# A change to a kernel

A Trainium2 kernel in raw Bass. Each change is traced through the code before it is run; then its result is given, and at the end why.

## The inputs

From the reference program:

~~~python
kernel_name = 'mk_flamingo_gated_d4_seqx_r8_2cd954'
~~~

The reference program's inputs, by name, type and shape:

~~~text
x: float32 [32, 64, 256]
ctx_2048: float32 [32, 64, 256]
mask_BxS2_bk0: bool [32, 64]
g_xattn: float32 [4]
g_ffn: float32 [4]
L0_ffn_gate_w: float32 [8, 256]
L0_ffn_w1: float32 [8, 256, 176]
L0_ffn_w3: float32 [8, 256, 176]
L0_ffn_w2: float32 [8, 176, 256]
L0_ffn_sw1: float32 [256, 352]
L0_ffn_sw3: float32 [256, 352]
L0_ffn_sw2: float32 [352, 256]
L1_xattn_Wq: float32 [256, 256]
L1_xattn_Wg: float32 [256, 256]
L1_xattn_bg: float32 [256]
L1_xattn_Wkv: float32 [512, 256]
L1_xattn_Wo: float32 [256, 256]
L1_ffn_router_w: float32 [8, 256]
L1_ffn_gate_w: float32 [8, 512, 256]
L1_ffn_up_w: float32 [8, 512, 256]
L1_ffn_down_w: float32 [8, 256, 512]
L2_xattn_Wq: float32 [256, 256]
L2_xattn_Wk: float32 [64, 256]
L2_xattn_Wv: float32 [64, 256]
L2_xattn_Wfc: float32 [256, 256]
L2_xattn_bfc: float32 [256]
L2_ffn_W1: float32 [7, 256, 256]
L2_ffn_Wg: float32 [7, 256, 256]
L2_ffn_W2: float32 [7, 256, 256]
L2_ffn_Ws1: float32 [256, 256]
L2_ffn_Wsg: float32 [256, 256]
L2_ffn_Ws2: float32 [256, 256]
L2_ffn_gate_w: float32 [256, 7]
L2_ffn_gate_b: float32 [7]
L2_ffn_biases: float32 [7]
L3_xattn_decay: float32 []
L3_xattn_W_in: float32 [256, 256]
L3_xattn_b_in: float32 [256]
L3_xattn_W_out: float32 [256, 256]
L3_xattn_b_out: float32 [256]
L3_xattn_gamma: float32 [256]
L3_xattn_beta: float32 [256]
L3_ffn_w1: float32 [1024, 256]
L3_ffn_w2: float32 [256, 1024]
~~~

## The kernel

This version passes the check below. Parts that the changes do not touch are left out, as marked.

~~~python
from contextlib import ExitStack
import numpy as np
import concourse.bass as bass
from concourse import mybir
ACT = mybir.ActivationFunctionType
ALU = mybir.AluOpType
AX = mybir.AxisListType
F32 = mybir.dt.float32
F32R = mybir.dt.float32r
BF16 = mybir.dt.bfloat16
U8 = mybir.dt.uint8
ds = bass.ds
P = 128
D = 256
# ... lines 15 to 17 left out
TILES = TOK // P
BT = 4
BLK = BT * P
BLOCKS = TILES // BT
LN_EPS = 1e-5
# ... lines 23 to 28 left out
SYNC, GPSIMD, SCALAR, VECTOR, TENSOR = range(5)
WORK = 19600
L1_RAW = 14000
# ... lines 32 to 35 left out
def build_program(nc, io):
    ctx = ExitStack()
    with ctx:
# ... lines 39 to 44 left out
        X = sb("resid", [P, TILES, D])
# ... lines 46 to 48 left out
        neg_half = sb("neg_half", [P, TILES])
        magic = sb("magic", [P, 1])
        gates = sb("gates", [P, 8])
        xn = sb("xn", [P, BT, D])
        ln_stat = sb("ln_stat", [P, TILES, 6])
        ln_mv = sb("ln_mv", [P, TILES, 2])
        ln_ve = sb("ln_ve", [P, TILES])
        ln_rstd = sb("ln_rstd", [P, TILES])
# ... lines 57 to 60 left out
        work = sb("work", [P, WORK])
        raw = sb("raw", [P, RAW])
# ... lines 63 to 68 left out
        bank = [ctx.enter_context(nc.psum_tensor(f"bank{i}", [P, 512], F32)) for i in range(8)]
# ... lines 70 to 87 left out
        def flat(ap):
            return ap.rearrange("p a b -> p (a b)")
        def x_tile(t):
            return flat(X[:, ds(t, 1), :])
# ... lines 92 to 95 left out
        def hold(eng, s, value):
            eng.wait_ge(s, value)
            eng.sem_inc(passed, 1)
        def linker(eng, s, base=0):
            count = [0]
            def link(ins):
                ins.then_inc(s, 1)
                count[0] += 1
                eng.wait_ge(s, base + count[0])
            link.count = count
            return link
        weight = Names()
        weight.loaded, weight.turned, weight.ready = sems("weight", "loaded turned ready")
        weight_counts = [(0, 0, 0)]
# ... lines 110 to 114 left out
        x_loaded, small_loaded = sems("x_loaded", "0 1 2 3"), sem("small_loaded")
        mask_in = sb("mask_in", [P, TILES, P], U8)
        const_set, gates_set, ident_set = sem("const_set"), sem("gates_set"), sem("ident_set")
# ... lines 118 to 138 left out
            dve.wait_ge(gates_set, 1)
# ... lines 140 to 171 stand in the diff
                    dve.tensor_tensor(flat(xlo[:, c:c + 1, ds(i * BLK, BLK)]), bank[at + c][:, :],
# ... lines 173 to 181 left out
            def scalar(act, i, at=0):
                for c in range(DC):
# ... lines 184 to 190 stand in the diff
        scan.loaded, scan.masks, scan.keep, scan.chain = sems("scan", "loaded masks keep chain")
        scan.strip = sb("scan_strip", [P, 2 * BATCH - 2])
        scan.totals = sb("scan_totals", [1, BATCH])
# ... lines 194 to 200 stand in the diff
            of_half = lay(2)
            def sync(sp):
                sp.dma_start(decay, io["L3_xattn_decay"].partition_broadcast(P)).then_inc(scan.loaded, 16)
            def gpsimd(pool):
                pool.memset(of_row, 0.0).then_inc(scan.masks, 1)
                for h in range(2):
                    pool.wait_ge(scan.masks, 1 + h)
                    pool.affine_select(out=of_row, in_=of_row, compare_op=ALU.not_equal, fill=1.0,
                                       base=1 - SEQ * (h + 1), pattern=[[1, SEQ]], channel_multiplier=1).then_inc(scan.masks, 1)
# ... lines 210 to 237 stand in the diff
        RING_LOADS = 16 * TILES // RING
        def inside(t):
            return not isinstance(t, int) or 0 <= t < TILES
# ... lines 241 to 248 left out
        def layer0_attention(before, done):
# ... lines 250 to 271 left out
            def gpsimd(pool):
# ... lines 273 to 275 left out
                pool.affine_select(out=same3, in_=same3, compare_op=ALU.is_ge, fill=0.0, base=0,
                                   pattern=[[-SEQ, 2], [0, SEQ]], channel_multiplier=1).then_inc(s.same, 1)
# ... lines 278 to 284 stand in the diff
                        if k == 0:
                            hold(pool, s.ctx, i * 16 + 16)
                        if not isinstance(i, int) or i:
# ... lines 288 to 295 stand in the diff
                    act.wait_ge(s.score_ps, t - 1)
                act.activation(flat(inT[:, k % 2]), IN[k % 2][:, :], ACT.Copy).then_inc(s.inT, 1)
# ... lines 298 to 310 left out
                over_tiles(act, step)
# ... lines 312 to 332 stand in the diff
                    if inside(t + 2):
# ... lines 334 to 391 left out
        def make_router(name, use, lay, scratch, lead, experts, top, gate, w_rows, dram_w, dram_b=None, dram_bias=None):
# ... lines 393 to 455 left out
            def tensor_turn(pe, i):
                hold(pe, r.logitsT, first_block + i + 1)
                for k in range(BT):
                    tp = pe.transpose(bank[5][:, k * E:(k + 1) * E], logitsT[0:E, k * P:(k + 1) * P], ident[0:E, 0:E])
                tp.then_inc(r.turned_ps, 1)
# ... lines 461 to 468 left out
            def scalar_last(act):
                act.wait_ge(r.soft, use + 1)
                act.activation(prob, r.logits, ACT.Exp).then_inc(r.exp, 1)
# ... lines 472 to 474 left out
            def vector_lead(dve):
                links.append(linker(dve, r.chain, chain0))
                if lead:
                    links[0](dve.tensor_scalar(flat(r.shares[:, 0:lead, :]), ones[:, 0:lead * TILES], gate, None, ALU.mult))
# ... lines 479 to 521 left out
        def make_entry(norm, router, quant=None):
# ... lines 523 to 529 stand in the diff
                        if quant:
                            quant.vector(dve, norm, i, through[i % 2])
                    if i:
                        norm.vector_rest(dve, i - 1, (i - 1) % 2 * DC)
            def gpsimd(pool):
                norm.gpsimd_stats(pool)
            def scalar(act):
                for i in range(BLOCKS + 2):
                    if i < BLOCKS:
                        norm.scalar(act, i, i % 2 * DC)
                        if quant:
                            quant.scalar(act, i)
                    if i >= 2:
                        router.scalar_keep(act, i - 2)
                    if 1 <= i <= BLOCKS:
                        router.scalar_logits(act, i - 1)
            def tensor(pe):
                for i in range(BLOCKS + 2):
# ... lines 548 to 553 left out
                    if 1 <= i <= BLOCKS:
                        router.tensor_logits(pe, norm, i - 1)
# ... lines 556 to 563 stand in the diff
            per = 1 + max(e for pieces in outputs for e, _, _ in pieces)
# ... lines 565 to 570 stand in the diff
                s.raw, s.raw_free, s.zeroed, s.whi, s.wlo, s.w_free, s.up1, s.up2, s.silu, s.hid, s.ahi, s.alo,
                s.down, s.shares, s.acc
            ) = gated_sems
            NC = len(chunks)
            UNITS = BLOCKS * NC
            ACCS = BLOCKS * per
            NL = load.count
            width = up_width
# ... lines 579 to 586 stand in the diff
                return w[:, slot, at:at + chunks[q][1]]
            def down_w(w, slot, q, p0, n):
                at = 2 * DC * width + q * D
# ... lines 590 to 598 stand in the diff
                group(0)
                with sp.Fori(0, looped) as i:
                    group(i + 1)
# ... lines 602 to 612 stand in the diff
                                       ALU.subtract).then_inc(s.wlo, 1)
# ... lines 614 to 643 left out
            def scalar(act):
                split_high(act, 0, 0)
                entry.scalar(act)
                scalar_group(act, 0, 0, True, routing=True)
                over_groups(act, lambda n, slot, more: scalar_group(act, n, slot, more))
            def vector_group(dve, n, slot, routing=False):
# ... lines 650 to 652 left out
                for u in range(UNITS):
                    U = was.units + n * UNITS + u
# ... lines 655 to 659 left out
                    dve.wait_ge(s.ahi, U + 1)
                    dve.tensor_tensor(alo[0:m, u % 2, :], act32[0:m, u % 2, :], ahi[0:m, u % 2, :].bitcast(F32),
# ... lines 662 to 669 stand in the diff
                b, q = divmod(u, NC)
# ... lines 671 to 673 left out
            def add_output(dve, n, slot, b, e, U):
                Y = was.accs + (n * BLOCKS + b) * per + e
# ... lines 676 to 678 left out
                for k in range(BT):
                    t = b * BT + k
# ... lines 681 to 689 stand in the diff
                if was.groups == 0:
                    dve.sem_inc(s.hid, 2)
# ... lines 692 to 753 left out
        def layer0_experts(before, done):
            EXPERTS, HALF = 8, P // 2
# ... lines 756 to 777 left out
            load.count = 12
# ... lines 779 to 785 stand in the diff
# ... lines 786 to 840 left out
            def scalar(act):
# ... lines 842 to 847 left out
                def step(t, k):
# ... lines 849 to 854 left out
                    if inside(t):
# ... lines 856 to 861 left out
# ... lines 862 to 875 stand in the diff
# ... lines 876 to 888 left out
                    if inside(t - 1):
# ... lines 890 to 898 left out
                        dve.tensor_tensor(attended[:, 1 - j, :].rearrange("p (h e) -> p h e", h=HEADS), scaled[:, 1 - j, :].rearrange("p (h e) -> p h e", h=HEADS),
                                          per_den[:, 1 - j, :].unsqueeze(2).to_broadcast([P, HEADS, HD]), ALU.mult).then_inc(s.att, 1)
# ... lines 901 to 906 stand in the diff
                hold(pe, norm.xn, norm.first * BT + t + 1)
# ... lines 908 to 1008 left out
            def scalar(act, i):
                act.wait_ge(n.tp, n.first + i + 1)
                for c in range(DC):
                    act.activation(dst[:, c, i * BLK:(i + 1) * BLK], bank[6 + c][:, :], ACT.Copy, bias=-MAGIC).then_inc(n.turned, 1)
# ... lines 1013 to 1017 left out
        def layer1_experts(before, done):
            E, I = 8, 512
            IC = I // P
            AHEAD, PEAK_AHEAD, SHIFT_AHEAD = 6, 5, 1
            RING = 8
            RELUS = 4
# ... lines 1024 to 1027 left out
            MAT = I * D // P
# ... lines 1029 to 1053 left out
            turn = bank[4][:, :]
            w_turn = bank[5][:, :].bitcast(BF16)
            totals = bank[5][:, 0:3]
            CHAIN = 7
            units = E * TILES
            after = whole_used
            after.tern_signal = s.tern
            after.raw, after.size, after.total, after.chain, after.tern = E * 48, E * 3, E, 2 + E * CHAIN, E * 3 + 3
# ... lines 1062 to 1078 stand in the diff
                        n = 2 * i + slot
                        sp.wait_ge(s.size, n * 3)
# ... lines 1081 to 1092 left out
            def vector_scale(dve, n, slot, op):
# ... lines 1094 to 1109 left out
                else:
                    share = router.shares[:, n, :] if isinstance(n, int) else flat(router.shares[:, ds(n, 1), :])
                    ins = dve.scalar_tensor_tensor(out_factor[:, slot, :], factor, of_down, share, ALU.mult, ALU.mult)
# ... lines 1113 to 1124 left out
            def tensor_turn(pe, n, m):
                hold(pe, s.tern, n * 3 + m + 4)
                hold(pe, s.w, n * 3 + m + 1)
                rows, cols = (DC, IC) if m == DOWN else (IC, DC)
                for c in range(cols):
                    for a in range(rows):
                        at = (c * rows + a) * P
                        tp = pe.transpose(w_turn[:, at:at + P], tern[:, m, (a * cols + c) * P:(a * cols + c + 1) * P], identb[:, :])
                tp.then_inc(s.w_tp, 1)
# ... lines 1134 to 1147 left out
            def scalar_back(act, n, t):
                act.wait_ge(s.turned, n * TILES + t + 3)
                act.activation(wholeT[:, t % 2, :], turn, ACT.Copy, bias=-MAGIC).then_inc(s.wholeT, 1)
# ... lines 1151 to 1172 left out
            def vector_back(dve, n, t):
                U = n * TILES + t
                dve.wait_ge(s.down, U + 1)
# ... lines 1176 to 1181 stand in the diff
                    for c in range(DC):
                        mm = pe.matmul(bank[2 * m + t % 2][:, :], xqT[:, c, t * P:(t + 1) * P], up_w[:, slot, m, c, :],
                                       start=c == 0, stop=c == DC - 1)
                mm.then_inc(s.up, 1)
# ... lines 1186 to 1207 left out
            def gpsimd(pool):
# ... lines 1209 to 1214 left out
                def step(n, slot, more):
                    for t in range(TILES):
                        if t + AHEAD < TILES or more:
                            gpsimd_prod(pool, *following(n, t, slot, AHEAD)[0:2])
                        if t < 9 and t % 3 == 0 and more:
# ... lines 1220 to 1232 stand in the diff
                for t in range(AHEAD):
# ... lines 1234 to 1247 left out
                over_experts(act, step)
# ... lines 1249 to 1273 stand in the diff
                        vector_peak(dve, 0, t - (AHEAD - PEAK_AHEAD))
                for t in range(1, PEAK_AHEAD, 2):
# ... lines 1276 to 1281 stand in the diff
                            vector_once(dve, *following(n, t, slot, AHEAD)[0:2])
# ... lines 1283 to 1296 left out
            def tensor(pe):
# ... lines 1298 to 1301 left out
                pe.wait_ge(router.kept, router.all_kept)
                tensor_total(pe, 0)
# ... lines 1304 to 1312 stand in the diff
                        if t == TOTAL_AT and another(n):
# ... lines 1314 to 1328 left out
        def layer2_attention(before, done):
            HEADS, GROUPS, HD = 32, 8, 8
            GD = GROUPS * HD
            PAIRS = HEADS // GROUPS // 2
# ... lines 1333 to 1336 left out
            SLOTS = 2 * QB
            ROUND = SLOTS * PAIRS
# ... lines 1339 to 1366 left out
            def inside(i, x, units):
                return not isinstance(i, int) or 0 <= x < units
# ... lines 1369 to 1446 left out
            def scalar(act):
# ... lines 1448 to 1464 left out
                def step(i, x):
# ... lines 1466 to 1474 left out
                    if 1 <= x % PART <= 4 and inside(i, x + PART, UNITS):
# ... lines 1476 to 1486 stand in the diff
                    rows = slice(half * SEQ, (half + 1) * SEQ)
# ... lines 1488 to 1494 stand in the diff
                    if x % PART == 0 and inside(i, x + PART, UNITS):
                        for e in range(PT):
                            vector_norm(dve, (nth(i, x, PART) + 1) * PT + e, (x // PART + 1) % 2 * PT + e)
                    if inside(i, x, UNITS):
                        U = i * ROUND + x
# ... lines 1500 to 1516 left out
                    if x % 4 == 1 and inside(i, x - 9, UNITS):
                        t = nth(i, x - 9, TILE_U)
# ... lines 1519 to 1524 stand in the diff
                    hold(pe, s.qT, h)
# ... lines 1526 to 1634 left out
        def make_whole_weights():
            w = Names()
            I = 1024
            IC = I // P
            MAT = I * D // P
# ... lines 1640 to 1650 left out
            was = whole_used
# ... lines 1652 to 1658 stand in the diff
            def scalar_sizes(act):
                act.wait_ge(whole.raw, was.raw + 32)
# ... lines 1661 to 1665 left out
            def vector(dve):
                dve.wait_ge(whole.total, was.total + 1)
                link = linker(dve, whole.chain, was.chain)
                link(dve.tensor_scalar(w.mean, bank[5][:, 0:2], 1.0 / (I * D), QUANT_EPS, ALU.mult, ALU.max))
                link(dve.reciprocal(per_mean, w.mean))
                link(dve.tensor_scalar(w.out_factor, w.mean[:, DOWN:DOWN + 1], gates[:, 7:8], None, ALU.mult))
                for m in range(2):
                    v = raw_m[:, m, :]
                    link(dve.tensor_scalar(v, v, per_mean[:, m:m + 1], MAGIC, ALU.mult, ALU.add))
                    link(dve.tensor_scalar(tern[:, m, :], v, MAGIC, -1.0, ALU.subtract, ALU.max))
                    dve.tensor_scalar(tern[:, m, :], tern[:, m, :], 1.0, None, ALU.min).then_inc(whole.tern, 1)
            def tensor_turn(pe):
                for q in range(4):
                    m, half = divmod(q, 2)
                    pe.wait_ge(whole.tern, was.tern + m + 1)
                    for j in range(IC):
                        at = j * D + half * P if m == UP else (j % 2) * I + (half * IC // 2 + j // 2) * P
                        tp = pe.transpose(bank[q][:, :].bitcast(BF16)[:, j * P:(j + 1) * P], tern[:, m, at:at + P], identb[:, :])
                    tp.then_inc(whole.w_tp, 1)
# ... lines 1685 to 1693 left out
        def layer3_attention(before, done):
# ... lines 1695 to 1753 left out
            def scalar(act):
# ... lines 1755 to 1773 left out
# ... lines 1774 to 1785 stand in the diff
# ... lines 1786 to 1797 left out
                def outputs(i):
# ... lines 1799 to 1801 left out
                    for k in range(BT):
                        t = i * BT + k
                        dve.scalar_tensor_tensor(scaled[:, i % 2, k, :], y[:, t, :], mean_var[:, t, 0:1], gain, ALU.subtract, ALU.mult).then_inc(s.scaled, 1)
                    for k in range(BT):
# ... lines 1806 to 1811 stand in the diff
# ... lines 1812 to 1858 left out
        def layer3_experts(before, done):
            I = 1024
            IC = I // P
            HALF = I // 2
            UP = 0
            weights = whole_weights.made
            up_w, down_w, out_factor = weights.up, weights.down, weights.out_factor
# ... lines 1866 to 1869 left out
# ... lines 1870 to 1876 stand in the diff
                s.prod, s.peak, s.pair, s.rate, s.turned, s.wholeT, s.down, s.acc
# ... lines 1878 to 1894 left out
            def scalar_back(act, T, k):
                act.wait_ge(s.turned, was.turned + T + 1)
                for h in range(2):
                    act.activation(wholeT[:, k % 2, h * HALF:(h + 1) * HALF], bank[4 + h][:, :], ACT.Copy, bias=-MAGIC).then_inc(s.wholeT, 1)
            def vector_front(dve, T, k):
# ... lines 1900 to 1902 left out
                dve.wait_ge(s.peak, was.peak + T + 1)
# ... lines 1904 to 1916 stand in the diff
                for h in range(2):
                    for c in range(DC):
                        mm = pe.matmul(bank[2 * (k % 2) + h][:, :], flat(xqT[:, c:c + 1, ds(T * P, P)]), up_w[:, c, h * HALF:(h + 1) * HALF],
                                       start=c == 0, stop=c == DC - 1)
                mm.then_inc(s.up, 1)
            def tensor_turn(pe, T, k):
                hold(pe, s.shifted, was.shifted + T + 1)
                for c in range(IC):
                    tp = pe.transpose(bank[4 + c // 4][:, c % 4 * P:(c % 4 + 1) * P], shifted[:, k % 2, c * P:(c + 1) * P], ident[:, :])
                tp.then_inc(s.turned, 1)
            def tensor_down(pe, T, k):
                hold(pe, s.wholeT, was.wholeT + T * 2 + 2)
                hold(pe, s.acc, was.acc + T - 1)
                for c in range(IC):
                    mm = pe.matmul(bank[6 + k % 2][:, 0:D], wholeT[:, k % 2, c * P:(c + 1) * P], down_w[:, c, :],
# ... lines 1932 to 1938 stand in the diff
                for i in range(BLOCKS):
                    quant.scalar(act, i)
                for T in range(2):
                    scalar_gelu(act, T, T)
# ... lines 1943 to 1955 stand in the diff
                dve.wait_ge(quant.chain, 2 * 2 * BLOCKS)
                dve.tensor_scalar(gelu_scale, quant.step, weights.mean[:, UP:UP + 1], None, ALU.mult).then_inc(s.chain, 1)
                dve.wait_ge(s.chain, was.chain + weights.CHAIN + 1)
                vector_front(dve, 0, 0)
                def step(i, more):
                    for k in range(BT):
# ... lines 1962 to 1969 stand in the diff
# ... lines 1970 to 1976 left out
# ... lines 1977 to 1985 stand in the diff
        done = sem("done")
# ... lines 1987 to 2027 left out
def kernel(**inputs):
# ... lines 2029 to 2032 left out
    for name in INPUTS:
# ... lines 2034 to 2037 left out
        io[name] = nc.dram_tensor("in_" + name, a.shape, mybir.dt.from_np(a.dtype), kind="ExternalInput").ap()
# ... lines 2039 to 2041 left out
~~~

## The check

Each version is built for the chip and then run in the instruction-level simulator with its race detector on. The run must end, and the outputs must be finite and agree with the reference within bounds. A version can fail by a data race, a semaphore race, a deadlock, NaN or inf, wrong values, a read of memory that it has not written, or a refusal by the build. The simulator fills memory that was never written with NaN and refuses most reads of bytes that still belong to an earlier tile. The race detector takes semaphore waits and drains, with what follows from them, as order. Queue order serves between TensorE's matmuls and transposes, except in the row-tile case below; on another engine it does not order a compute instruction's write after an earlier compute instruction's read, whatever the distance. It also counts as data races, when nothing orders them, two engines on one PSUM bank and 32-partition quadrant, reads included; two matmuls from different row tiles of one tiling mode into one bank and quadrant; and two Pool instructions in which different Q7 cores both read or both write the same 16 partitions, the cores being counted from each operand's start partition. A wait on an engine's compute instruction covers its earlier compute instructions. Most reads of SBUF or PSUM bytes last written under another tensor's name are refused, padding included.

## Change 1, to the kernel above

~~~diff
--- before.py
+++ after.py
@@ -140,32 +140,39 @@
         def setup_tensor(pe):
             pe.wait_ge(ident_set, 2)
         norm_sems = sems("norm", "stat rstd xn tp hi lo")
+        def next_stat(dve, t):
+            dve.bn_stats(flat(ln_stat[:, ds(t, 1), :]), x_tile(t)).then_inc(norm_sems[0], 1)
         def make_norm(sublayer, parts=None, split=None, turn=0):
             n = Names()
             n.stat, n.rstd, n.xn, n.tp, n.hi, n.lo = norm_sems
             n.first = (sublayer - (sublayer == 7)) * BLOCKS
             n.first_tp = turn * BLOCKS
             n.first_lo = (split or 0) * BLOCKS
-            n.rstd_there = sublayer * 2 + 2
-            def vector_stats(dve, arrived=None):
+            def vector_stats(dve):
                 for t in range(TILES):
-                    if arrived and t % BT == 0:
-                        dve.wait_ge(arrived[t // BT], 16)
-                    dve.bn_stats(ln_stat[:, t, :], X[:, t, :]).then_inc(n.stat, 1)
+                    next_stat(dve, t)
+            def vector_means(dve):
                 dve.wait_ge(n.stat, sublayer * 2 * TILES + TILES)
                 for t in range(TILES):
                     dve.bn_aggr(ln_mv[:, t, :], ln_stat[:, t, :]).then_inc(n.stat, 1)
-            def gpsimd_stats(pool):
-                pool.wait_ge(n.stat, (sublayer + 1) * 2 * TILES)
-                pool.tensor_scalar(ln_ve[:, :], ln_mv[:, :, 1], LN_EPS, 1.0, ALU.add, ALU.mult).then_inc(n.rstd, 1)
-                pool.wait_ge(n.rstd, sublayer * 2 + 1)
-                pool.tensor_tensor(ln_rstd[:, :], ln_ve[:, :], neg_half[:, :], ALU.pow).then_inc(n.rstd, 1)
+            def gpsimd_stats(pool, blocks=range(BLOCKS)):
+                for i in blocks:
+                    tiles = slice(i * BT, (i + 1) * BT)
+                    pool.wait_ge(n.stat, sublayer * 2 * TILES + TILES + (i + 1) * BT)
+                    pool.tensor_scalar(ln_ve[:, tiles], ln_mv[:, tiles, 1], LN_EPS, 1.0, ALU.add, ALU.mult).then_inc(n.rstd, 1)
+                    pool.wait_ge(n.rstd, sublayer * TILES + i * BT + 1)
+                    pool.tensor_tensor(ln_rstd[:, tiles], ln_ve[:, tiles], neg_half[:, tiles], ALU.pow).then_inc(n.rstd, BT - 1)
+            def vector_tile(dve, t, k, into):
+                there = sublayer * TILES + (t - k) + BT
+                if isinstance(t, int):
+                    dve.wait_ge(n.rstd, there)
+                else:
+                    hold(dve, n.rstd, there)
+                dve.tensor_scalar(into, x_tile(t), flat(ln_mv[:, ds(t, 1), 0:1]), ln_rstd[:, ds(t, 1)],
+                                  ALU.subtract, ALU.mult).then_inc(n.xn, 1)
             def vector_norm(dve, i, into=xn):
-                dve.wait_ge(n.rstd, n.rstd_there)
                 for k in range(BT):
-                    t = i * BT + k
-                    dve.tensor_scalar(into[:, k, :], x_tile(t), flat(ln_mv[:, ds(t, 1), 0:1]), ln_rstd[:, ds(t, 1)],
-                                      ALU.subtract, ALU.mult).then_inc(n.xn, 1)
+                    vector_tile(dve, i * BT + k, k, into[:, k, :])
             def vector_rest(dve, i, at=0):
                 for c in range(DC):
                     dve.wait_ge(n.hi, (n.first_tp + i) * DC + c + 1)
@@ -184,7 +191,9 @@
                     act.wait_ge(n.tp, (n.first_tp + i) * DC + c + 1)
                     to = flat(xhi[:, c:c + 1, ds(i * BLK, BLK)]) if parts is None else parts[:, c, :]
                     act.activation(to, bank[at + c][:, :], ACT.Copy).then_inc(n.hi, 1)
-            n.vector_stats, n.gpsimd_stats = vector_stats, gpsimd_stats
+            n.stats_here = sublayer == 1
+            n.all_there = (sublayer + 1) * TILES
+            n.vector_stats, n.vector_means, n.gpsimd_stats, n.vector_tile = vector_stats, vector_means, gpsimd_stats, vector_tile
             n.vector_norm, n.vector_rest, n.tensor, n.scalar = vector_norm, vector_rest, tensor, scalar
             return n
         scan = Names()
@@ -194,7 +203,7 @@
         def make_scan():
             STEPS = int(np.log2(SEQ))
             lay = Layout()
-            lay.at = L1_RAW
+            lay.at = L1_RAW + 11 * D
             decay, power, series, weigh = lay(1), lay(STEPS), lay(SEQ), lay(SEQ)
             row_weight, weight_sum = lay(1), lay(1)
             of_row = lay(SEQ)
@@ -210,28 +219,34 @@
             def scalar(act):
                 act.wait_ge(scan.loaded, 16)
                 act.activation(decay, decay, ACT.Sigmoid).then_inc(scan.keep, 1)
-            def vector(dve):
+            links = []
+            def vector_powers(dve):
                 dve.wait_ge(scan.keep, 1)
                 dve.wait_ge(scan.masks, 3)
                 link = linker(dve, scan.chain)
+                links.append(link)
                 link(dve.memset(scan.strip[:, :], 0.0))
                 link(dve.memset(of_half, 0.0))
                 link(dve.memset(of_half[0:SEQ, 0:1], 1.0))
                 link(dve.memset(of_half[SEQ:P, 1:2], 1.0))
+                link(dve.memset(series[:, 0:1], 1.0))
                 link(dve.tensor_copy(power[:, 0:1], decay))
                 for n in range(1, STEPS):
                     link(dve.tensor_tensor(power[:, n:n + 1], power[:, n - 1:n], power[:, n - 1:n], ALU.mult))
-                link(dve.memset(series[:, 0:1], 1.0))
+            def vector_series(dve):
                 for n in range(STEPS):
                     m = 1 << n
-                    link(dve.tensor_scalar(series[:, m:2 * m], series[:, 0:m], power[:, n:n + 1], series[:, m - 1:m], ALU.mult, ALU.add))
+                    links[0](dve.tensor_scalar(series[:, m:2 * m], series[:, 0:m], power[:, n:n + 1], series[:, m - 1:m], ALU.mult, ALU.add))
+            def vector_weights(dve):
+                link = links[0]
                 link(dve.tensor_reduce(weight_sum, series, AX.X, ALU.add))
                 link(dve.tensor_tensor(weigh, series, of_row, ALU.mult))
                 link(dve.tensor_reduce(row_weight, weigh, AX.X, ALU.add))
                 link(dve.tensor_scalar(scan.strip[:, BATCH - 2:BATCH], of_half, row_weight, 1.0 / SEQ, ALU.mult, ALU.mult))
                 link(dve.tensor_scalar(scan.totals[:, :], ones[0:1, 0:BATCH], weight_sum[0:1], 1.0 / SEQ, ALU.mult, ALU.mult))
                 scan.ready = link.count[0]
-            return sync, gpsimd, scalar, vector
+            scan.vector_steps = (vector_powers, vector_series, vector_weights)
+            return sync, gpsimd, scalar
         scan_programs = make_scan()
         RING = 4
         ctx_here = sems("ctx_here", "0 1 2 3")
@@ -278,7 +293,7 @@
                 pool.wait_ge(s.same, 2)
                 pool.affine_select(out=same3, in_=same3, compare_op=ALU.is_ge, fill=0.0, base=SEQ - 1,
                                    pattern=[[SEQ, 2], [0, SEQ]], channel_multiplier=-1).then_inc(s.same, 1)
-                norm.gpsimd_stats(pool)
+                norm.gpsimd_stats(pool, range(1))
                 def here(i):
                     for k in range(RING):
                         t = i * RING + k
@@ -288,8 +303,10 @@
                             hold(pool, s.in_ps, t - RING + 1)
                         pool.tensor_copy(ctx_in[:, k, :], flat(context[:, ds(t, 1), :])).then_inc(s.here, 1)
                 here(0)
+                norm.gpsimd_stats(pool, range(1, BLOCKS))
                 with pool.Fori(1, BLOCKS) as i:
                     here(i)
+                pool.memset(raw[:, :], 0.0).then_inc(gated_sems[2], 1)
             def scalar_in(act, t, k):
                 act.wait_ge(s.in_ps, t + 1)
                 if not isinstance(t, int) or t >= 2:
@@ -312,21 +329,24 @@
             def vector_norm(dve, t, k):
                 if not isinstance(t, int) or t >= RING:
                     hold(dve, s.in_ps, t - RING + 1)
-                dve.tensor_scalar(xn[:, k, :], x_tile(t), flat(ln_mv[:, ds(t, 1), 0:1]), ln_rstd[:, ds(t, 1)],
-                                  ALU.subtract, ALU.mult).then_inc(norm.xn, 1)
+                norm.vector_tile(dve, t, k, xn[:, k, :])
             def vector(dve):
-                dve.wait_ge(small_loaded, 48)
-                dve.wait_ge(s.same, 3)
-                dve.tensor_tensor(mask, mask_in[:, :, :], same_batch.unsqueeze(1).to_broadcast([P, TILES, P]), ALU.mult).then_inc(s.mask, 1)
-                dve.wait_ge(s.mask, 1)
-                dve.tensor_scalar(flat(mask_low), flat(mask), 1e30, -1e30, ALU.mult, ALU.add).then_inc(s.mask, 1)
-                dve.tensor_reduce(seen, mask, AX.X, ALU.max).then_inc(s.mask, 1)
-                norm.vector_stats(dve, x_loaded)
-                scan_programs[VECTOR](dve)
-                dve.wait_ge(s.mask, 3)
-                dve.wait_ge(norm.rstd, norm.rstd_there)
+                for i in range(BLOCKS):
+                    dve.wait_ge(x_loaded[i], 16)
+                    for t in range(i * BT, (i + 1) * BT):
+                        next_stat(dve, t)
+                    if i == 0:
+                        dve.wait_ge(small_loaded, 48)
+                        dve.wait_ge(s.same, 3)
+                        dve.tensor_tensor(mask, mask_in[:, :, :], same_batch.unsqueeze(1).to_broadcast([P, TILES, P]), ALU.mult).then_inc(s.mask, 1)
+                    elif i == 1:
+                        dve.wait_ge(s.mask, 1)
+                        dve.tensor_scalar(flat(mask_low), flat(mask), 1e30, -1e30, ALU.mult, ALU.add).then_inc(s.mask, 1)
+                norm.vector_means(dve)
                 for t in range(2):
                     vector_norm(dve, t, t)
+                dve.tensor_reduce(seen, mask, AX.X, ALU.max).then_inc(s.mask, 1)
+                dve.wait_ge(s.mask, 3)
                 def step(t, k):
                     j = k % 2
                     k2 = (k + 2) % RING
@@ -523,7 +543,9 @@
             n = Names()
             through = (xn, ctx_sb)
             def vector(dve):
-                norm.vector_stats(dve)
+                if norm.stats_here:
+                    norm.vector_stats(dve)
+                norm.vector_means(dve)
                 for i in range(BLOCKS + 1):
                     if i < BLOCKS:
                         norm.vector_norm(dve, i, through[i % 2])
@@ -556,8 +578,8 @@
             n.vector, n.gpsimd, n.scalar, n.tensor = vector, gpsimd, scalar, tensor
             return n
         gated_sems = sems("gated", "raw raw_free zeroed whi wlo w_free up1 up2 silu hid ahi alo down shares acc")
-        gated_counts = [(0, 0, 0, 0, 0, 0)]
-        def gated_experts(name, sublayer, split, turn, gate, before, done, experts, top, router_args, chunks, outputs, groups, load, up_width, down_chunks):
+        gated_counts = [(0, 0, 0, 0, 0)]
+        def gated_experts(name, sublayer, split, turn, gate, before, done, experts, top, router_args, chunks, outputs, groups, load, up_width, down_chunks, more_steps=()):
             lay = Layout()
             hidden = lay(4, BLK)
             silu, act32 = hidden[:, 0:2, :], hidden[:, 2:4, :]
@@ -565,6 +587,7 @@
             router = make_router(name, split, lay, (flat(xn), flat(ctx_sb)), per, experts, top, gate, *router_args)
             norm = make_norm(sublayer, split=split, turn=turn)
             entry = make_entry(norm, router)
+            steps = router.vector_steps + more_steps
             shares_now = lay(2 * per, TILES)
             s = Names()
             (
@@ -579,8 +602,8 @@
             used = 2 * DC * width + down_chunks * D
             looped = (groups - 2) // 2 * 2
             was = Names()
-            was.raw, was.zeroed, was.groups, was.units, was.shares, was.accs = gated_counts[-1]
-            gated_counts.append((was.raw + groups * 16 * NL, was.zeroed + 1, was.groups + groups, was.units + groups * UNITS,
+            was.raw, was.groups, was.units, was.shares, was.accs = gated_counts[-1]
+            gated_counts.append((was.raw + groups * 16 * NL, was.groups + groups, was.units + groups * UNITS,
                                  was.shares + groups, was.accs + groups * ACCS))
             def up_w(w, slot, mat, c, q):
                 at = (mat * DC + c) * width + chunks[q][0]
@@ -590,9 +613,10 @@
                 return w[p0:p0 + n, slot, at:at + D]
             raw_up = raw[:, 0:2 * DC * width].rearrange("p (m c w) -> p m c w", m=2, c=DC)
             raw_down = raw[:, 2 * DC * width:used].rearrange("p (q d) -> p q d", q=down_chunks)
+            raw_ready = (s.zeroed, 1) if was.groups == 0 else (weight.turned, weight_counts[-1][1])
             def sync(sp):
                 router.sync(sp)
-                sp.wait_ge(s.zeroed, was.zeroed + 1)
+                sp.wait_ge(*raw_ready)
                 def group(n):
                     sp.wait_ge(s.raw_free, was.groups + n + 1)
                     load(sp, n, raw_up, raw_down, s.raw)
@@ -602,11 +626,11 @@
                 for n in range(1 + looped, groups):
                     group(n)
             def gpsimd(pool):
+                if was.groups == 0:
+                    pool.sem_inc(s.raw_free, 1)
                 pool.wait_ge(*before)
                 router.gpsimd(pool)
                 entry.gpsimd(pool)
-                if was.groups == 0:
-                    pool.sem_inc(s.raw_free, 1)
                 def split_low(n, slot):
                     hold(pool, s.whi, was.groups + n + 1)
                     pool.tensor_tensor(wlo[:, slot, 0:used], raw[:, 0:used], whi[:, slot, 0:used].bitcast(F32),
@@ -662,8 +686,8 @@
                                       ALU.subtract).then_inc(s.alo, 1)
                     if u:
                         add_outputs(dve, n, slot, u - 1)
-                    if routing and u < len(router.vector_steps):
-                        router.vector_steps[u](dve)
+                    if routing and u < len(steps):
+                        steps[u](dve)
                 add_outputs(dve, n, slot, UNITS - 1)
             last_chunk = {e: max(q for q in range(NC) for x, _, _ in outputs[q] if x == e) for e in range(per)}
             def add_outputs(dve, n, slot, u):
@@ -681,9 +705,12 @@
                     ins = dve.scalar_tensor_tensor(X[:, t, :], bank[4 + 2 * y_slot + k // 2][:, k % 2 * D:k % 2 * D + D],
                                                    shares_now[:, slot * per + e, t:t + 1], X[:, t, :], ALU.mult, ALU.add)
                 ins.then_inc(s.acc, 1)
+                if isinstance(n, int) and n == groups - 1 and e == per - 1:
+                    dve.wait_ge(s.acc, Y + 3)
+                    for k in range(BT):
+                        next_stat(dve, b * BT + k)
             def vector(dve):
                 dve.wait_ge(*before)
-                dve.memset(raw[:, 0:used], 0.0).then_inc(s.zeroed, 1)
                 router.vector_weights(dve)
                 router.vector_lead(dve)
                 entry.vector(dve)
@@ -779,7 +806,8 @@
             return gated_experts("f0", 1, 0, 0, gates[:, 4:5], before, done, EXPERTS, 2, (True, io["L0_ffn_gate_w"]),
                                  chunks=[(0, P), (P, P), (2 * P, L0_I - HALF)],
                                  outputs=[[(0, 0, P)], [(0, 0, rest), (1, HALF, HALF)], [(1, 0, L0_I - HALF)]],
-                                 groups=EXPERTS // 2 + 1, load=load, up_width=3 * P, down_chunks=3)
+                                 groups=EXPERTS // 2 + 1, load=load, up_width=3 * P, down_chunks=3,
+                                 more_steps=scan.vector_steps)
         def layer1_attention(before, done):
             HEADS = 16
             HD = D // HEADS
@@ -862,14 +890,12 @@
                         act.activation(gate[:, j, :], VAL[:, D:2 * D], ACT.Tanh, scale=0.5).then_inc(s.gate, 1)
                 over_tiles(act, step)
             def vector_norm(dve, t, k):
-                dve.tensor_scalar(xn[:, k, :], x_tile(t), flat(ln_mv[:, ds(t, 1), 0:1]), ln_rstd[:, ds(t, 1)],
-                                  ALU.subtract, ALU.mult).then_inc(norm.xn, 1)
+                norm.vector_tile(dve, t, k, xn[:, k, :])
             def vector(dve):
                 dve.wait_ge(*before)
-                norm.vector_stats(dve)
+                norm.vector_means(dve)
                 dve.memset(values[:, :, :, P:AUG].rearrange("p j c h -> p (j c) h"), 1.0).then_inc(s.ones, 1)
                 dve.wait_ge(s.mask, 5)
-                dve.wait_ge(norm.rstd, norm.rstd_there)
                 for t in range(2):
                     vector_norm(dve, t, t)
                 def step(t, k):
@@ -901,6 +927,9 @@
                     if inside(t):
                         dve.wait_ge(s.grown, t + 1)
                         dve.scalar_tensor_tensor(keyq[:, j, :], KEYQ[:, :], 0.0, grown[:, j, :], ALU.max, ALU.add).then_inc(s.keyq, 1)
+                    if inside(t - 2):
+                        hold(dve, done, before[1] + t - 1)
+                        next_stat(dve, t - 2)
                 over_tiles(dve, step)
             def tensor_in(pe, t, k):
                 hold(pe, ctx_here[k], t // RING * 16 + 16 if isinstance(t, int) else (t - k) * (16 // RING) + 16)
@@ -1062,17 +1091,18 @@
             after.w_tp, after.w = E * 3, E * 3 + 1
             after.up = after.relu = after.peak = after.pair = after.wholeT = after.down = units
             after.rate, after.shifted, after.turned, after.acc = units // 2, units + RING, units + 2, units + 2
+            raw_free = gated_counts[-1][1] + 1
             even = E - 2
             def sync(sp):
-                sp.wait_ge(*before)
                 router.sync(sp)
+                sp.wait_ge(gated_sems[1], raw_free)
                 def load(n, slot):
                     for m, w in ((GATE, "L1_ffn_gate_w"), (UP, "L1_ffn_up_w"), (DOWN, "L1_ffn_down_w")):
                         width = I if m == DOWN else D
                         src = io[w][ds(n, 1)].rearrange("o (a p) k -> p (o a) k", p=P)
                         sp.dma_start(raw_m[slot][m].rearrange("p (a k) -> p a k", k=width), src).then_inc(s.raw, 16)
                 load(0, 0)
-                sp.wait_ge(s.size, 3)
+                sp.wait_ge(s.tern, 6)
                 load(1, 1)
                 with sp.Fori(1, E // 2) as i:
                     for slot in range(2):
@@ -1176,6 +1206,9 @@
                 dve.wait_ge(s.pair, (n * (TILES // 2) + t // 2) * 2 + 2)
                 dve.scalar_tensor_tensor(X[:, t, :], bank[6 + t % 2][:, 0:D], out_scale[:, t:t + 1], X[:, t, :],
                                          ALU.mult, ALU.add).then_inc(s.acc, 1)
+                if isinstance(n, int) and n == E - 1:
+                    dve.wait_ge(s.acc, U + 3)
+                    next_stat(dve, t)
             def tensor_up(pe, n, t, slot):
                 hold(pe, s.once, n * TILES + t + 1)
                 for m in (GATE, UP):
@@ -1220,13 +1253,14 @@
                             ternary(pool, n + 1, 1 - slot, *divmod(t, 3))
                 over_experts(pool, step)
             def scalar(act):
-                entry.scalar(act)
-                router.scalar_last(act)
+                act.wait_ge(*before)
                 act.sem_inc(s.w, 1)
                 for m in range(3):
                     scalar_size(act, 0, 0, m)
+                entry.scalar(act)
                 for m in range(3):
                     scalar_weights(act, 0, 0, m)
+                router.scalar_last(act)
                 for m in range(3):
                     scalar_size(act, 1, 1, m)
                 act.sem_inc(s.shifted, RING)
@@ -1249,25 +1283,25 @@
             def vector(dve):
                 dve.wait_ge(*before)
                 dve.sem_inc(s.tern, 3)
+                dve.sem_inc(s.once, 2)
+                dve.sem_inc(s.acc, 2)
                 router.vector_weights(dve)
                 entry.vector(dve)
-                router.vector_lead(dve)
-                for step in router.vector_steps:
-                    step(dve)
                 dve.wait_ge(quant.chain, 2 * BLOCKS)
                 dve.tensor_tensor(step3, quant.step, quant.step, ALU.mult).then_inc(s.chain, 1)
                 dve.wait_ge(s.chain, 1)
                 dve.tensor_tensor(step3, step3, quant.step, ALU.mult).then_inc(s.chain, 1)
                 dve.wait_ge(s.chain, 2)
-                for op in range(CHAIN):
+                for op in range(2):
                     vector_scale(dve, 0, 0, op)
                 for m in range(3):
                     for part in range(3):
                         ternary(dve, 0, 0, m, part)
-                for op in range(CHAIN):
-                    vector_scale(dve, 1, 1, op)
-                dve.sem_inc(s.once, 2)
-                dve.sem_inc(s.acc, 2)
+                router.vector_lead(dve)
+                for step in router.vector_steps:
+                    step(dve)
+                for op in range(2, CHAIN):
+                    vector_scale(dve, 0, 0, op)
                 for t in range(AHEAD):
                     vector_once(dve, 0, t)
                     if t >= AHEAD - PEAK_AHEAD:
@@ -1276,6 +1310,8 @@
                     vector_unit(dve, 0, t, 0)
                     if t < PEAK_AHEAD - 1:
                         vector_rate(dve, 0, t, 0)
+                for op in range(CHAIN):
+                    vector_scale(dve, 1, 1, op)
                 def step(n, slot, more):
                     for t in range(TILES):
                         if t + AHEAD < TILES or more:
@@ -1304,9 +1340,11 @@
                 for m in range(3):
                     tensor_turn(pe, 0, m)
                 pe.wait_ge(s.w, 4)
+                pe.sem_inc(s.turned, 2)
+                for t in range(2):
+                    tensor_up(pe, 0, t, 0)
                 tensor_total(pe, 1)
-                pe.sem_inc(s.turned, 2)
-                for t in range(AHEAD):
+                for t in range(2, AHEAD):
                     tensor_up(pe, 0, t, 0)
                 def step(n, slot, more):
                     for t in range(TILES):
@@ -1476,11 +1514,10 @@
                         scalar_stages[x % PART - 1](act, nth(i, x, PART) + 1, (x // PART + 1) % 2)
                 over_units(act, step, 9)
             def vector_norm(dve, t, k):
-                dve.tensor_scalar(xn[:, k, :], x_tile(t), flat(ln_mv[:, ds(t, 1), 0:1]), ln_rstd[:, ds(t, 1)],
-                                  ALU.subtract, ALU.mult).then_inc(norm.xn, 1)
+                norm.vector_tile(dve, t, k, xn[:, k, :])
             def vector(dve):
                 dve.wait_ge(*before)
-                norm.vector_stats(dve)
+                norm.vector_means(dve)
                 dve.memset(vblk.rearrange("p b c a -> p (b c a)"), 0.0).then_inc(s.ones, 1)
                 dve.wait_ge(s.ones, 1)
                 for half in range(2):
@@ -1488,7 +1525,6 @@
                     dve.memset(vblk[rows, :, :, half * AUG + HD], 1.0).then_inc(s.ones, 1)
                 dve.wait_ge(weight.loaded, was.loaded + 16 * 5)
                 dve.tensor_scalar(bias, raw_b, gates[:, 2:3], None, ALU.mult).then_inc(s.bias, 1)
-                dve.wait_ge(norm.rstd, norm.rstd_there)
                 for t in range(PT):
                     vector_norm(dve, t, t)
                 def step(i, x):
@@ -1519,6 +1555,8 @@
                         dve.wait_ge(s.out, t + 1)
                         dve.wait_ge(s.biased, t + 1)
                         dve.scalar_tensor_tensor(x_tile(t), OUT[:, 2 * P:2 * P + D], gates[:, 2:3], x_tile(t), ALU.mult, ALU.add).then_inc(done, 1)
+                        hold(dve, done, before[1] + t + 1)
+                        next_stat(dve, t)
                 over_units(dve, step, 10)
             def tensor_context(pe, h, at):
                 if not isinstance(h, int) or h:
@@ -1652,7 +1690,7 @@
             raw_m = raw[:, 0:2 * MAT].rearrange("p (m k) -> p m k", m=2)
             w.CHAIN = 7
             def sync(sp):
-                sp.wait_ge(gated_sems[1], gated_counts[-1][2] + 1)
+                sp.wait_ge(gated_sems[1], gated_counts[-1][1] + 1)
                 for m, name in ((UP, "L3_ffn_w1"), (DOWN, "L3_ffn_w2")):
                     sp.dma_start(raw_m[:, m, :].rearrange("p (a k) -> p a k", k=I if m == DOWN else D),
                                  io[name].rearrange("(a p) k -> p a k", p=P)).then_inc(whole.raw, 16)
@@ -1774,12 +1812,12 @@
                 whole.scalar_keep(act)
             def vector(dve):
                 dve.wait_ge(*before)
-                norm.vector_stats(dve)
+                norm.vector_means(dve)
                 dve.wait_ge(weight.loaded, was.loaded + 16 * 6)
                 dve.tensor_scalar(gain, affine[:, 0, :], gates[:, 3:4], None, ALU.mult).then_inc(s.affine, 1)
                 dve.tensor_scalar(offset, affine[:, 1, :], gates[:, 3:4], None, ALU.mult).then_inc(s.affine, 1)
                 whole.vector(dve)
-                dve.wait_ge(norm.rstd, norm.rstd_there)
+                dve.wait_ge(norm.rstd, norm.all_there)
                 dve.scalar_tensor_tensor(shift, ln_mv[:, :, 0], -1.0, ln_rstd[:, :], ALU.mult, ALU.mult).then_inc(s.affine, 1)
                 def sums(i):
                     for k in range(BT):
@@ -1806,6 +1844,9 @@
                         t = i * BT + k
                         dve.wait_ge(s.scaled, t + 1)
                         dve.scalar_tensor_tensor(X[:, t, :], scaled[:, i % 2, k, :], rstd[:, t:t + 1], X[:, t, :], ALU.mult, ALU.add).then_inc(done, 1)
+                    for k in range(BT):
+                        dve.wait_ge(done, before[1] + i * BT + k + 1)
+                        next_stat(dve, i * BT + k)
                 for i in range(BLOCKS + 1):
                     if i < BLOCKS:
                         sums(i)
@@ -1870,7 +1911,7 @@
             hidden, shifted, wholeT = lay(2, I), lay(2, I), lay(2, I, dt=BF16)
             xqT = lay(DC, TOK, dt=BF16)
             quant = make_quant(1, lay, flat(hidden), xqT)
-            peak, unit, rate, out_scale = lay(2), lay(2), lay(2), lay(2)
+            peak, unit, rate, out_scale = lay(2), lay(2), lay(2), lay(BT)
             s = Names()
             (
                 s.raw, s.size, s.total, s.chain, s.ternary, s.tern, s.shifted, s.w_tp, s.w, s.up, s.relu, s.once,
@@ -1904,13 +1945,13 @@
                 dve.tensor_scalar(unit[:, j], peak[:, j], QUANT_EPS, 1.0 / 127, ALU.max, ALU.mult).then_inc(s.pair, 1)
                 hold(dve, s.pair, was.pair + T * 2 + 1)
                 dve.reciprocal(rate[:, j], unit[:, j]).then_inc(s.rate, 1)
-                dve.tensor_scalar(out_scale[:, j], unit[:, j], out_factor, None, ALU.mult).then_inc(s.pair, 1)
+                dve.tensor_scalar(out_scale[:, k % BT:k % BT + 1], unit[:, j], out_factor, None, ALU.mult).then_inc(s.pair, 1)
                 dve.wait_ge(s.rate, was.rate + T + 1)
                 dve.tensor_scalar(shifted[:, k % 2, :], hidden[:, k % 2, :], rate[:, j], MAGIC, ALU.mult, ALU.add).then_inc(s.shifted, 1)
             def vector_back(dve, T, k):
                 dve.wait_ge(s.down, was.down + T + 1)
                 dve.wait_ge(s.pair, was.pair + T * 2 + 2)
-                dve.scalar_tensor_tensor(x_tile(T), bank[6 + k % 2][:, 0:D], out_scale[:, k % 2:k % 2 + 1], x_tile(T),
+                dve.scalar_tensor_tensor(x_tile(T), bank[6 + k % 2][:, 0:D], out_scale[:, k % BT:k % BT + 1], x_tile(T),
                                          ALU.mult, ALU.add).then_inc(s.acc, 1)
             def tensor_up(pe, T, k):
                 hold(pe, s.relu, was.relu + T * 2 - 2)
@@ -1932,7 +1973,8 @@
                                    start=c == 0, stop=c == IC - 1)
                 mm.then_inc(s.down, 1)
             def over_blocks(eng, step):
-                with eng.Fori(0, BLOCKS - 1) as i:
+                step(0, True)
+                with eng.Fori(1, BLOCKS - 1) as i:
                     step(i, True)
                 step(BLOCKS - 1, False)
             def scalar(act):
@@ -1943,13 +1985,13 @@
                 def step(i, more):
                     for k in range(BT):
                         T = i * BT + k
-                        scalar_back(act, T, k)
                         if k + 2 < BT or more:
                             scalar_gelu(act, T + 2, k)
+                        scalar_back(act, T, k)
                 over_blocks(act, step)
             def vector(dve):
                 dve.wait_ge(*before)
-                norm.vector_stats(dve)
+                norm.vector_means(dve)
                 for i in range(BLOCKS):
                     norm.vector_norm(dve, i, through[i % 2])
                     quant.vector(dve, norm, i, through[i % 2])
@@ -1962,8 +2004,10 @@
                         T = i * BT + k
                         if k + 1 < BT or more:
                             vector_front(dve, T + 1, k + 1)
-                        vector_back(dve, T, k)
+                        if k or not isinstance(i, int) or i:
+                            vector_back(dve, T - 1, (k - 1) % BT)
                 over_blocks(dve, step)
+                vector_back(dve, TILES - 1, BT - 1)
                 dve.wait_ge(s.acc, was.acc + TILES)
                 dve.sem_inc(done, TILES)
             def tensor(pe):
@@ -1977,9 +2021,9 @@
                 def step(i, more):
                     for k in range(BT):
                         T = i * BT + k
-                        tensor_turn(pe, T, k)
                         if k + 2 < BT or more:
                             tensor_up(pe, T + 2, k)
+                        tensor_turn(pe, T, k)
                         tensor_down(pe, T, k)
                 over_blocks(pe, step)
             return sync, gpsimd, scalar, vector, tensor
~~~

### Trace

1. Hunks in order.
- make_norm: `next_stat`, `vector_means`, per-block `gpsimd_stats`, `vector_tile`; ln_stat, ln_ve, ln_rstd, `norm.stat`, `norm.rstd`.
- make_scan: work offset moves to `L1_RAW + 11 * D`; DVE part becomes three steps.
- layer0_attention: pool stats split; `pool.memset(raw)` incs `gated_sems[2]`; DVE start reordered.
- make_entry: stats only for sublayer 1.
- gated_experts: zeroing leaves DVE, `raw_ready`, early `raw_free`, five-field counts, `more_steps`, stats after the last adds.
- layers 1 and 2 attention: `vector_tile`, stats after `done`.
- layer1_experts: sync waits on `raw_free`, then `tern`; starts reordered on four engines.
- whole weights: count index 2 becomes 1.
- layer 3: stats after `done`; experts swap order, delay `vector_back`, `out_scale` grows to BT.

2. Statistic counts. x_loaded has four members, so BLOCKS=4, TILES=16. Each sublayer adds 16 bn_stats and 16 bn_aggr, 32 in all, so `sublayer * 2 * TILES + TILES` is the end of the stats. Pool block i waits for 16+(i+1)*4 beyond the base. Block 0 waits for 20, block 3 for 32. All increments are DVE's, in order.

3. Can `norm.rstd` be met by the wrong increments? Each block adds 1 (tensor_scalar) then 3 (pow): totals 1, 4, 5, 8, ..., 16. Pow of block 1 waits for 5, which needs pow of block 0. DVE waits for 4, 8, 12, 16 by `(t - k) + BT`; tile 0 gives 4, tile 6 in slot 2 gives 8, tile 15 in slot 3 gives 16. Without pow 0 the count cannot reach 4. Closed; `all_there` is 16 per sublayer as well.

4. Is ln_stat overwritten under a bn_aggr read? DVE queue order does not serve there. Before any later `next_stat`, DVE has waited on rstd, which Pool raised after waiting on bn_aggr's own increments. That covers the reads. For ln_ve, the old pow is covered because DVE waited for its rstd before issuing the new aggr. Closed.

5. Layer 0 DVE start. `s.mask` runs 1 (mask), 2 (mask_low), 3 (seen). mask_low and seen both follow `wait_ge(s.mask, 1)`; the wait for 3 precedes the loop. Pool raises `same` before it waits for stats, so no cycle forms.

6. Scan. The series memset is now before `vector_series`, and each link waits. f0 has 4*3=12 units in which to run `steps`; the router's step count is left out. Indices 0 to 2 of `scan_programs` stay.

7. Counts. raw_free gets 1 plus one per group: f0 has 9//2 = 4, plus 1, 5 groups, so 6, and layer1_experts waits for 5+1=6. The tuple's field 1 is now groups, as used in both places. `gated_sems[2]` is zeroed. These agree.

8. Layer1_experts. `tern` reaches 6 by `sem_inc(3)` and three matrices, none of which needs load(1). PE's up(0) and up(1) need once 1 and 2, given at once; `pe.wait_ge(s.w, 4)` follows ACT's entry.scalar, so xqT is written and banks 0-3 are read by ACT; DVE's reads precede the `tern` that PE waited on. tensor_total(1) writes bank 5 after s.w 4, so ACT's read of w_turn is over. ACT's scalar_last waits for DVE's router steps, which come after the ternary work that feeds scalar_weights. No cycle. The added `act.wait_ge(*before)` orders the early scalar_size.

9. Layer 3 experts. out_scale slot of front(T+1) was read by back(T-3). front(T) was issued after back(T-3), and front(T+1) waits on pair increments that cover it. Does front(T+1) overwrite `shifted[k % 2]` under turn(T-1)? Formerly back(T-1) waited on down(T-1) before front(T+1); now only back(T-2) stands before it, and PE's up(T+1) is ahead of turn(T-1). A direct wait on `turned` may stand in the three unprinted lines of vector_front; this stays open.

10. Banks 4 and 5 there: down(T-1) holds wholeT for scalar_back(T-1) before turn(T), so turn(T) is ordered. wholeT's reuse follows `turned`, which follows down(T-1). Closed.

11. Gated start. The removed line `dve.memset(raw[:, 0:used], 0.0).then_inc(s.zeroed, 1)` stood after `dve.wait_ge(*before)`. So sp's load, and whatever waited on `s.raw`, came after the previous sublayer. Pool's `sem_inc(s.raw_free, 1)` also stood after its wait on `before`.

12. Now Pool raises zeroed at the end of its layer 0 work. Its last `here` trip waits for at most in_ps 16-4=12, so several tiles are still unfinished. raw_free is raised before Pool's `before` wait. sp may load group 0 while attention still runs. raw itself is free.

13. Who reads raw next? `def scalar(act): split_high(act, 0, 0)` is ACT's first line, before entry.scalar, with no `before` wait. It raises `s.whi`, so it writes whi slot 0, used = 2*2*384+3*256 = 2304 columns. Is whi in the shared work region? Its allocation is left out. hidden takes 2048, ahi and alo about 2048, whi and wlo four slots of 2304 = 9216: 13312, close under L1_RAW=14000, which fits a layout inside work.

14. If so, PE and DVE may still read attention data there for the final tiles while ACT writes whi. ACT's own attention queue ends before DVE's last X update. What formerly ordered it was the zeroed chain, now gone. The second gated use has the same shape: `raw_ready` is weight.turned, which comes early in a sublayer. The body of split_high is left out; a wait inside it on w_free raised after `before` would close this.

15. Layer 1 to 3 stats: done values before[1]+t-1, t+1 and i*BT+k+1 each name the tile read, so X is current. Gated: `wait_ge(s.acc, Y + 3)` matches a base of 2, as in layer1_experts; e == per-1 is the last add of a block (last chunk 2 against 1).

16. Weighing. Counts, banks and cycles close. The printed lines leave two lost orders: ACT's first whi write, no longer behind `before`, and `shifted`, no longer behind back(T-1). Both would be unordered accesses in SBUF, the first met earlier. Either may be closed by an unprinted wait, so the forecast is a data race with moderate confidence.

Verdict before the run: it fails with a data race (chance of passing: 46 in 100).

### Result

The version failed with a data race.

~~~text
RaceCondition: Single-core race (core 0)
WRITE(work) without proper synchronization with prior op READ(work) which is PE instruction #6741, but this WRITE is only synchronized with PE instructions through #6740.
Prior Instruction I-14728 :  PE Matmult out=[dt.float32@bank4_set:[[512, 128], [1, 128]]] in=[dt.float32@ident_set:[[128, 128], [1, 128]], dt.float32@work_set+13367:[[19600, 128], [1, 128]]] start_tensor_calc=True stop_tensor_calc=True is_transpose=True tile_size=(128, 128) tile_position=(0, 0) 
Current Instruction I-7697 : DVE TensorScalarPtr wait:S[whole_rate]>=67 out=[dt.float32@work_set+13367:[[19600, 128], [1, 1024]]] in=[dt.float32@work_set+11319:[[19600, 128], [1, 1024]], dt.float32@work_set+18527:[[19600, 128], [1, 1]], 12582912] op0=AluOpType.mult reverse0=False op1=AluOpType.add reverse1=False apply_transpose=False is_tensor_scalar_addr=False is_scalar_tensor_tensor=False is_tensor_tensor_scan=False negate_second_output=False  update:S[whole_shifted]++1
~~~

## Trying a fix

Step 9 found it. DVE's write at `whole_rate` 67 (64 + T + 1, T = 2) is `vector_front(2)` writing `shifted[0]`; PE #6741 is `tensor_turn(0)`, now behind `tensor_up(2)`, which ends at #6740. The write needs `turned` from turn(T-2).

~~~diff
--- before.py
+++ after.py
@@ -1947,4 +1947,5 @@
                 dve.reciprocal(rate[:, j], unit[:, j]).then_inc(s.rate, 1)
                 dve.tensor_scalar(out_scale[:, k % BT:k % BT + 1], unit[:, j], out_factor, None, ALU.mult).then_inc(s.pair, 1)
+                hold(dve, s.turned, was.turned + T - 1)
                 dve.wait_ge(s.rate, was.rate + T + 1)
                 dve.tensor_scalar(shifted[:, k % 2, :], hidden[:, k % 2, :], rate[:, j], MAGIC, ALU.mult, ALU.add).then_inc(s.shifted, 1)
~~~

The last transpose of turn(T-2) brings `turned` to `was.turned + T - 1`, so the wait covers all eight reads of the slot. Turn(T-2) needs only front(T-2) and earlier work, so no cycle forms; T = 0 and 1 ask for counts already reached. The remaining risk is `hidden`: `scalar_gelu(T + 2)` now precedes `scalar_back(T)`, and its own wait is unprinted. The run passed gelu(2) without complaint, so that wait likely exists. Chance of passing: 85 in 100.

The patched version passed the check.

The pass confirms that waiting for turn(T-2) cures the fault for the check; the patched version was not run on a chip. The swaps and the delayed `vector_back` stay; DVE is held only where a `shifted` write would outrun that turn. The try's "needs only front(T-2) and earlier work" is false: in PE's queue up(T) also stands ahead of turn(T-2), without a cycle. The pass shows that `hidden` is ordered; that a wait inside `scalar_gelu` does it remains a guess at left-out lines.

## Why change 1 failed

The check's rule decides: a wait on an engine's compute instruction covers its earlier compute instructions, not later ones. Before the change, `vector_back(T)`, with its wait on `down`, stood before `vector_front(T+2)`; both PE's turn-before-up order and ACT's `scalar_back` before `scalar_gelu` also put tile T+2's gelu after turn(T). The change took away all three.

On a chip the Trainium skill's architecture page calls unsynchronised access by independent engines a real hazard. A late transpose would read tile 2's values; turn(0) follows up(2) directly and would often win. Not run.

The trace in hindsight. Partly by a wrong cause: the real fault was found in step 9 but ranked second, behind a `whi` race that no run shows.

Step 9 decided it. Its doubt about three unprinted lines is settled: no sufficient wait stands there.

Step 16, "the first met earlier", is false: the report names `shifted`, and the patched version passes with the early zeroing and `raw_free` kept. That also closes steps 12 to 14 for the checker. Steps 13 and 14 rested on the unprinted `whi` allocation and the body of `split_high`.

Step 7, "f0 has 9//2 = 4", is false: `EXPERTS // 2` is 8//2 = 4; the 5 groups and 6 stand.

To carry over. When a change swaps two instructions on one queue or delays a consumer, recheck each reused slot's overwrite: find which waits covered the earlier read, and whether one of them, directly or through others, still rests on a compute instruction at or after that read, or a drain after it, in the reader's queue.
